# A change to a kernel

A Trainium2 kernel in raw Bass. Each change is traced through the code before it is run; then its result is given, and at the end why.

## The inputs

The reference program's inputs, by name, type and shape:

~~~text
x: float32 [64, 32, 512]
ctx_512: float32 [64, 257, 256]
L0_xattn_Wq: float32 [512, 512]
L0_xattn_Wkv: float32 [1024, 256]
L0_xattn_Wo: float32 [512, 512]
L0_attn_wq: float32 [512, 512]
L0_attn_w_down: float32 [512, 256]
L0_attn_wk_up: float32 [256, 512]
L0_attn_wv_up: float32 [256, 512]
L0_attn_wo: float32 [512, 512]
L0_ffn_Wr: float32 [512, 8]
L0_ffn_W1: float32 [8, 512, 768]
L0_ffn_W2: float32 [8, 768, 512]
L0_ffn_W3: float32 [8, 512, 768]
~~~

## The kernel

This version passes the check below. Parts that the changes do not touch are left out, as marked.

~~~python
from contextlib import ExitStack
import numpy as np
import concourse.bass as bass
from concourse import mybir
from concourse.alu_op_type import AluOpType as ALU
F32 = mybir.dt.float32
F32R = mybir.dt.float32r
I32 = mybir.dt.int32
U32 = mybir.dt.uint32
ACT = mybir.ActivationFunctionType
AX_X = mybir.AxisListType.X
P = 128
# ... lines 13 to 16 left out
def need(eng, sem, value):
    if isinstance(value, int) and value <= 0:
        return
    eng.wait_ge(sem, value)
# ... lines 21 to 56 left out
def cross_attention(nc, ctx0, x_in, ctx_in, Wq, Wkv, Wo, x_res, ident, quad_mask, vlast_dram, ahead):
    n_tile = x_res.shape[1]
# ... lines 59 to 64 left out
    BT = P // HD
# ... lines 66 to 70 left out
    with ExitStack() as ctx:
# ... lines 72 to 88 left out
        waiter = sb("waiter", [P, 1])
# ... lines 90 to 93 left out
        def statistics(dve, i):
            dve.bn_stats(st6[:], x_res[:, i, :]).then_inc(v_ln, 1)
            dve.wait_ge(v_ln, LN * i + 1)
            dve.memset(waiter[:], 0.0)
# ... lines 98 to 100 left out
        def normalise(dve, i):
            need(dve, pe_X, i)
# ... lines 103 to 105 left out
        def rstd_of(pool, i):
            pool.wait_ge(v_ln, LN * i + 3)
            need(pool, v_ln, LN * i)
# ... lines 109 to 230 left out
        pe_Q, pe_OP = sem("pe_Q"), sem("pe_OP")
        a_T, a_K, a_V, a_E, a_PT, a_O = (sem(n) for n in ("a_T", "a_K", "a_V", "a_E", "a_PT", "a_O"))
        a_X, a_Q = sem("a_X"), sem("a_Q")
        v_T, v_K, v_mx, v_N, v_PT, v_PL, v_O = (sem(n) for n in ("v_T", "v_K", "v_mx", "v_N", "v_PT", "v_PL", "v_O"))
        v_R = sem("v_R")
        v_Q, a_Qh, v_OP = sem("v_Q"), sem("a_Qh"), sem("v_OP")
# ... lines 237 to 239 left out
        with nc.Block() as block:
            @block.sync
            def _(sp):
                def body(i, first, last):
                    for j in range(BT):
                        s = BT * i + j
                        need(sp, pe_T, s - BT + 1)
# ... lines 247 to 249 left out
                        need(sp, v_PL, s - BT + 1)
# ... lines 251 to 254 left out
                    if first:
                        ahead(sp)
                peeled(sp, n_tile, body)
            def transpose_z(pe, s, i, j):
                pe.wait_ge(z_got[j], 16 * i + 16)
                for k in range(KL):
                    for c in range(CH):
                        at = (k * CH + c) * P
                        mm = pe.transpose(bank_misc[:, at:at + P], z_in[:, j, c, k * P:(k + 1) * P], ident[:])
                mm.then_inc(pe_T, 1)
            def turn_x(pe, i):
                pe.wait_ge(v_ln, LN * i + 4)
                for k in range(KC):
                    mm = pe.transpose(bank_misc[:, k * P:(k + 1) * P], xn[:, k * P:(k + 1) * P], ident[:])
                mm.then_inc(pe_X, 1)
            def project_q(pe, i):
                pe.wait_ge(a_X, i + 1)
                for m in range(NQ):
                    for k in range(KC):
                        mm = pe.matmul(bank_misc[:, m * P:(m + 1) * P], WqT[:, k, m * P:(m + 1) * P], xnT[:, k, :],
                                       start=(k == 0), stop=(k == KC - 1))
                mm.then_inc(pe_Q, 1)
            @block.tensor
            def _(pe):
                def turn_p(s):
                    need(pe, a_O, s)
                    need(pe, v_O, s)
                    for c in range(CH):
                        pe.wait_ge(v_N, s + 1)
                        for m in range(NQ):
                            mm = pe.transpose(bank_pt[c][:, m * P:(m + 1) * P], Pr[:, m, c * P:(c + 1) * P], ident[:])
                        mm.then_inc(pe_PT, 1)
                def turn_last(s):
                    pe.transpose(bank_o[0:LAST_ROWS, 0:P],
                                 p_last[:].rearrange("p a m -> p (a m)"), ident[:]).then_inc(pe_PL, 1)
                def values(s, j):
                    pe.wait_ge(g_PL, s + 1)
                    pe.matmul(bank_o[:], v_last[:], PL[:].rearrange("a m q -> a (m q)"), start=True, stop=False,
                              skip_group_check=True)
                    pe.wait_ge(a_V, 2 * s + 2)
                    pe.wait_ge(v_PT, s + 1)
                    pe.wait_ge(a_PT, s + 1)
                    for c in range(CH):
                        for m in range(NQ):
                            mm = pe.matmul(bank_o[:, m * P:(m + 1) * P], V[:, j % 2, c, m * P:(m + 1) * P],
                                           PT[:, c, m, :], start=False, stop=(c == CH - 1), skip_group_check=True)
                    mm.then_inc(pe_O, 1)
                def project_o(i):
                    pe.wait_ge(a_OT, i + 1)
                    pe.wait_ge(v_OT, i + 1)
                    for m in range(NQ):
                        mm = product(pe, bank_misc[:], (OT_hi[:, m, :], OT_lo[:, m, :]),
                                     (WoT_hi[:, m, :], WoT_lo[:, m, :]), m == 0, m == NQ - 1)
                    mm.then_inc(pe_OP, 1)
                turn_x(pe, 0)
                project_q(pe, 0)
                pe.wait_ge(a_Q, 1)
                transpose_z(pe, 0, 0, 0)
                def body(i, first, last):
                    for j in range(BT):
                        s = BT * i + j
                        some = not (first and j == 0)
                        pe.wait_ge(a_T, s + 1)
                        pe.wait_ge(v_T, s + 1)
                        for h in range(2):
                            need(pe, a_V, 2 * s + h - 1)
                            for m in (2 * h, 2 * h + 1):
                                for k in range(KL):
                                    mm = product(pe, bank_kv[h][:, (m % 2) * LAST:(m % 2 + 1) * LAST],
                                                 (Wkv_hi[:, k, m * P:(m + 1) * P], Wkv_lo[:, k, m * P:(m + 1) * P]),
                                                 (zT_hi[:, k].rearrange("p c q -> p (c q)"),
                                                  zT_lo[:, k].rearrange("p c q -> p (c q)")),
                                                 k == 0, k == KL - 1)
                            mm.then_inc(pe_K, 1)
                        if some:
                            turn_p(s - 1)
                            turn_last(s - 1)
                        for c in range(CH):
                            pe.wait_ge(a_K, 2 * s + c + 1)
                            pe.wait_ge(v_K, 2 * s + c + 1)
                            for k in range(KL):
# ... lines 336 to 345 stand in the diff
                            pe.wait_ge(v_K, 2 * s + m // 2 + 1)
                            if m < 2:
                                need(pe, a_E, 4 * s + m - 3)
                            elif some:
                                pe.wait_ge(v_PT if m == 2 else a_PT, s)
# ... lines 351 to 375 stand in the diff
                    r = slice(hh * HD, (hh + 1) * HD)
                    src = bank_o[r, :].rearrange("p (m q) -> p m q", m=NQ)[:, :, hh * HD:(hh + 1) * HD]
                    dst = OT[r, :, j * HD:(j + 1) * HD]
                    op = eng.copy(dst, src) if pe_first else eng.tensor_copy(dst, src)
                op.then_inc(done, 1)
            @block.scalar
            def _(act):
                def z_hi(s):
                    act.wait_ge(pe_T, s + 1)
                    act.copy(zT_hi[:].rearrange("p k c q -> p (k c q)"), bank_misc[:]).then_inc(a_T, 1)
                def x_out(i):
                    act.wait_ge(pe_X, i + 1)
                    act.copy(xnT[:].rearrange("p k q -> p (k q)"), bank_misc[:]).then_inc(a_X, 1)
                def q_hi(i):
                    act.wait_ge(pe_Q, i + 1)
                    need(act, v_Q, i)
                    act.mul(Qp[:], bank_misc[:], SCALE).then_inc(a_Q, 1)
                def spread_hi(i):
                    act.wait_ge(a_Q, i + 1)
                    need(act, pe_S, 4 * BT * i)
                    for hh in range(4):
                        r = slice(hh * HD, (hh + 1) * HD)
                        op = act.copy(Q_hi[r, :, :, r], Qp[r, :].rearrange("p (m b t) -> p m b t", m=NQ, b=BT))
                    op.then_inc(a_Qh, 1)
                def pt_out(s):
                    act.wait_ge(pe_PT, 2 * s + 2)
                    act.copy(PT[:, 1].rearrange("p m q -> p (m q)"), bank_pt[1][:]).then_inc(a_PT, 1)
                    act.wait_ge(pe_PL, s + 1)
                    need(act, g_PL, s)
                    act.copy(pl_parts[:], bank_o[0:LAST_ROWS, 0:P]).then_inc(a_PL, 1)
# ... lines 406 to 412 stand in the diff
                    if j == 0:
                        need(act, v_OT, i)
                    own_heads(act, i, j, (0, 1), a_O, True)
                x_out(0)
                q_hi(0)
                spread_hi(0)
                z_hi(0)
                def body(i, first, last):
                    for j in range(BT):
                        s = BT * i + j
                        some = not (first and j == 0)
                        for h in range(2):
# ... lines 425 to 432 stand in the diff
                            pt_out(s - 1)
# ... lines 434 to 441 stand in the diff
                                need(act, pe_PL, s)
# ... lines 443 to 457 stand in the diff
            @block.vector
            def _(dve):
                def z_lo(s):
                    dve.wait_ge(a_T, s + 1)
                    dve.tensor_tensor(zT_lo[:].rearrange("p k c q -> p (k c q)"), bank_misc[:],
                                      zT_hi[:].bitcast(F32).rearrange("p k c q -> p (k c q)"),
                                      ALU.subtract).then_inc(v_T, 1)
                def spread_lo(i):
                    dve.wait_ge(a_Qh, i + 1)
                    for hh in range(4):
                        r = slice(hh * HD, (hh + 1) * HD)
                        op = dve.tensor_tensor(Q_lo[r, :, :, r], Qp[r, :].rearrange("p (m b t) -> p m b t", m=NQ, b=BT),
                                               Q_hi[r, :, :, r].bitcast(F32), ALU.subtract)
                    op.then_inc(v_Q, 1)
                def pt_out(s, i, j):
                    dve.wait_ge(pe_PT, 2 * s + 1)
                    need(dve, pe_O, s)
                    dve.tensor_copy(PT[:, 0].rearrange("p m q -> p (m q)"), bank_pt[0][:]).then_inc(v_PT, 1)
                    dve.wait_ge(vl_got[j], 32 * i + 32)
                    dve.tensor_copy(v_last[:], v_last_in[:, j, :])
                    dve.wait_ge(a_PL, s + 1)
                    low = slice(LO_ROW, LAST_ROWS)
                    dve.tensor_tensor(pl_parts[low, :], bank_o[low, 0:P], pl_parts[low, :].bitcast(F32),
                                      ALU.subtract).then_inc(v_PL, 1)
                def ot_lo(i):
                    dve.wait_ge(a_OT, i + 1)
                    dve.tensor_tensor(OT_lo[:], OT[:], OT_hi[:].bitcast(F32), ALU.subtract).then_inc(v_OT, 1)
                def o_out(s, i, j):
                    dve.wait_ge(pe_O, s + 1)
                    if j == 0:
                        need(dve, v_OT, i)
                    own_heads(dve, i, j, (2, 3), v_O, False)
# ... lines 490 to 502 stand in the diff
                            dve.tensor_tensor(K_lo[:, 2 * h:2 * h + 2, 0:LAST],
# ... lines 504 to 531 stand in the diff
                        need(dve, pe_PL, s)
                        dve.tensor_tensor(p_last[:], Pr[:, :, LAST].unsqueeze(1).to_broadcast([P, LAST_ROWS // NQ, NQ]),
                                          rinv[:].unsqueeze(1).to_broadcast([P, LAST_ROWS // NQ, NQ]), ALU.mult)
# ... lines 535 to 548 stand in the diff
                    pool.wait_ge(v_PL, s + 1)
                    need(pool, pe_O, s)
                    pool.tensor_tensor(PL[:], pl_parts[:].bitcast(F32).unsqueeze(1).to_broadcast([LAST_ROWS, NQ, P]),
                                       quad_mask[:], ALU.mult).then_inc(g_PL, 1)
                def body(i, first, last):
                    for j in range(BT):
                        s = BT * i + j
                        need(pool, pe_S, 4 * s)
                        b = i * BT + j
                        pool.tensor_copy(K_hi[:, :, LAST], Kl_hi[:, :, bass.ds(b, 1)].rearrange("p m o -> p (m o)"))
                        pool.tensor_copy(K_lo[:, :, LAST], Kl_lo[:, :, bass.ds(b, 1)].rearrange("p m o -> p (m o)")
                                         ).then_inc(g_K, 1)
                        if not (first and j == 0):
                            mask_last(s - 1)
                        if j == 1 and not last:
                            rstd_of(pool, i + 1)
                peeled(pool, n_tile, body)
                mask_last(BT * n_tile - 1)
class Steps:
    def __init__(self, sem, names):
        self.sem, self.names, self.next = sem, names.split(), 0
    def done(self, op, name):
        assert self.names[self.next] == name, (name, self.names[self.next])
        self.next = (self.next + 1) % len(self.names)
        return op.then_inc(self.sem, 1)
    def wait(self, eng, i, name):
        need(eng, self.sem, len(self.names) * i + self.names.index(name) + 1)
def statistics(dve, steps, i, suffix, x, st6, mv, waiter):
    dve.memset(waiter[:], 0.0)
    steps.done(dve.bn_stats(st6[:], x), "stats" + suffix)
    steps.wait(dve, i, "stats" + suffix)
    dve.memset(waiter[:], 0.0)
    steps.done(dve.bn_aggr(mv[:], st6[:]), "aggr" + suffix)
    steps.wait(dve, i, "aggr" + suffix)
    steps.done(dve.tensor_scalar(mv[:, 1:2], mv[:, 1:2], EPS, None, ALU.add), "eps" + suffix)
def normalise(dve, steps, pool_steps, i, suffix, x, mv, rstd, out):
    pool_steps.wait(dve, i, "rstd" + suffix)
    steps.done(dve.tensor_scalar(out[:], x, mv[:, 0:1], rstd[:], ALU.subtract, ALU.mult), "xn" + suffix)
def self_attention_and_routing(nc, wq, w_down, wk_up, wv_up, wo, Wr, rope, x_res, ident, xs_dram,
                               gate_w, row_all, pick_all, count, region, Tlen):
    n_tile, C = x_res.shape[1], x_res.shape[2]
    E = Wr.shape[1]
    L = w_down.shape[1]
    KC, KL, NQ, HD, BT = C // P, L // P, C // P, 32, P // Tlen
    NH = C // HD
    SCALE = HD ** -0.5
    assert HD == Tlen
    with ExitStack() as ctx:
        def sb(name, shape, dt=F32):
            return ctx.enter_context(nc.sbuf_tensor(name, shape, dt))
        def steps(name, names):
            return Steps(ctx.enter_context(nc.semaphore(name)), names)
        Wq, Wdown = sb("sa_wq", [P, KC, C]), sb("sa_down", [P, KC, L])
        Wk, Wv, Wo = sb("sa_wk", [P, KL, C]), sb("sa_wv", [P, KL, C]), sb("sa_wo", [P, KC, C])
        Wg = sb("sa_wr", [P, KC, E])
        rope_t = sb("rope_t", [P, 2, HD])
        below = sb("below", [P, P])
        ones = sb("ones", [P, P])
        rank8 = sb("rank8", [P, E])
        start8 = sb("start8", [P, E])
        mhalf = sb("sa_mhalf", [P, 1])
        xn, xnT = sb("sa_xn", [P, C]), sb("sa_xnT", [P, KC, P])
        latT = sb("latT", [P, KL, P])
        tq1, tq2, tk1, tk2 = (sb(n, [P, C]) for n in ("tq1", "tq2", "tk1", "tk2"))
        qr, kr = sb("qr", [P, C]), sb("kr", [P, C])
        Vt = sb("Vt", [P, C])
        Qd = sb("Qd", [P, NQ, BT, P])
        KT = sb("sa_KT", [P, NQ, P])
        Ex, Pm = sb("Ex", [P, NQ * BT, Tlen]), sb("Pm", [P, NQ, P])
        mx, sm, ri = sb("mx", [P, NQ * BT]), sb("sm", [P, NQ * BT]), sb("ri", [P, NQ * BT])
        PTd = sb("PTd", [P, NQ, BT, P])
        OT = sb("sa_OT", [P, NQ, P])
        xn2, xn2T = sb("xn2", [P, C]), sb("xn2T", [P, KC, P])
        st6, mv, rstd = sb("sa_st6", [P, 6]), sb("sa_mv", [P, 2]), sb("sa_rstd", [P, 1])
        st6b, mvb, rstdb = sb("sb_st6", [P, 6]), sb("sb_mv", [P, 2]), sb("sb_rstd", [P, 1])
        waiter, carrier = sb("sa_waiter", [P, 1]), sb("sa_carrier", [P, 1])
        lg, cand = sb("lg", [P, E]), sb("cand", [P, E])
        oh = sb("oh", [P, 2, E])
        best, top = sb("best", [P, 2]), sb("top", [P, 2])
        both, dest = sb("both", [P, E]), sb("dest", [P, E])
        prod, posf = sb("prod", [P, 2, E]), sb("posf", [P, 2])
        idx = sb("idx", [P, 2], U32)
        dl, ex = sb("dl", [P, 1]), sb("ex", [P, 2])
        bank = [ctx.enter_context(nc.psum_tensor(f"sa_bank{i}", [P, 512], F32)) for i in range(8)]
        w_got = ctx.enter_context(nc.semaphore("sa_w_got"))
        c_set = ctx.enter_context(nc.semaphore("sa_c_set"))
        sent = ctx.enter_context(nc.semaphore("rows_sent"))
        pA, aA = steps("pA", "XT Q lat K V"), steps("aA", "xnT latT V")
        vL, gL = steps("vL", "stats aggr eps xn"), steps("gL", "rstd")
        vA, gA = steps("vA", "q k"), steps("gA", "qr kr")
        pB, aB, vB = steps("pB", "QT KT S"), steps("aB", "q kt exp"), steps("vB", "q mx sub sum rec prob")
        pC, pO, pD = steps("pC", "PT PV0 PV1 PV2 PV3"), steps("pO", "OP"), steps("pD", "XT2 G R")
        aC, aD = steps("aC", "pt ov0 ov1 ov2 ov3"), steps("aD", "xt2 ew")
        vC = steps("vC", "pt ov0 ov1 ov2 ov3 add")
        vD = steps("vD", "stats2 aggr2 eps2 xn2 lg top0 eq0 best0 oh0 less top1 eq1 best1 oh1 both dl e1 w0 w1 "
                         "dest prod pos idx cnt")
        gD = steps("gD", "rstd2")
        n_w = 7
# ... lines 647 to 655 left out
        with nc.Block() as block:
# ... lines 657 to 843 left out
            def _(dve):
                def A_stats(i):
                    statistics(dve, vL, i, "", x_res[:, i, :], st6, mv, waiter)
# ... lines 847 to 868 left out
                def D_stats(i):
                    statistics(dve, vD, i, "2", x_res[:, i, :], st6b, mvb, waiter)
                def D_norm(i):
                    need(dve, sent, 32 * i)
# ... lines 873 to 891 left out
                def D_place(i):
# ... lines 893 to 905 left out
                    need(dve, sent, 32 * i)
# ... lines 907 to 1012 left out
def tile_table(nc, xs_dram, count, row_all, pick_all, table, pos_all, E, n_work, rows, region, most):
    with ExitStack() as ctx:
# ... lines 1015 to 1026 left out
        ek, first, used, d1, d2, d3 = (sb(n, [P, n_work]) for n in ("t_ek", "t_first", "t_used", "t_d1", "t_d2", "t_d3"))
# ... lines 1028 to 1033 left out
        with nc.Block() as block:
# ... lines 1035 to 1045 left out
            def _(dve):
# ... lines 1047 to 1065 left out
                chain(dve.tensor_reduce(first[:], pastv[:], AX_X, ALU.max))
                chain(dve.tensor_scalar(used[:], ek[:], float(E), None, ALU.is_lt))
                chain(dve.tensor_tensor(d1[:], ks[:], first[:], ALU.subtract))
# ... lines 1069 to 1092 left out
def experts(nc, W1, W3, W2, xs_dram, ys_dram, table, n_work, rows, ident):
# ... lines 1094 to 1100 left out
    with ExitStack() as ctx:
# ... lines 1102 to 1130 left out
        with nc.Block() as block:
            @block.sync
            def _(sp):
# ... lines 1134 to 1149 left out
                def body(k, first, last):
                    load(k)
                    if not first:
# ... lines 1153 to 1157 left out
            def _(pe):
# ... lines 1159 to 1194 left out
                def body(k, first, last):
                    for j in range(NH):
                        if j == NH - 1 and not last:
# ... lines 1198 to 1206 left out
            def _(act):
# ... lines 1208 to 1223 left out
                def body(k, first, last):
                    for j in range(NH):
# ... lines 1226 to 1231 left out
                        if j == NH - 1 and not last:
                            x_hi(k + 1)
                        for ahead, c, q in when.get(j, ()):
                            if not (ahead and last):
                                split(k + ahead, c, q)
                    pM.wait(act, k, f"Y{NH - 1}")
                    need(act, y_put, 16 * k)
                    aM.done(act.copy(ysb[:, 0, :], bank_y[0][:]), "y")
                    if not last:
# ... lines 1241 to 1244 left out
            def _(dve):
# ... lines 1246 to 1259 left out
                def body(k, first, last):
                    for j in range(NH):
# ... lines 1262 to 1272 left out
                        if j == NH - 1 and not last:
                            x_lo(k + 1)
                        for ahead, c, q in when.get(j, ()):
                            if not (ahead and last):
                                split(k + ahead, c, q)
                    pM.wait(dve, k, f"Y{NH - 1}")
                    need(dve, y_put, 16 * k)
                    vM.done(dve.tensor_copy(ysb[:, 1, :], bank_y[1][:]), "y")
                    if not last:
# ... lines 1282 to 1284 left out
def combine(nc, x_res, ys_dram, gate_w, pos_all, out):
    n_tile, C = x_res.shape[1], x_res.shape[2]
    U = 4
    with ExitStack() as ctx:
# ... lines 1289 to 1301 left out
        with nc.Block() as block:
            @block.gpsimd
            def _(pool):
                pool.memset(one[:], 1.0).then_inc(c_set, 1)
                pool.wait_ge(c_set, 1)
                def body(g, first, last):
                    for u in range(U):
                        pool.wait_ge(v_idx, U * g + u + 1)
                        vS.wait(pool, g - 1, f"b{u}")
                        need(pool, carried, U * g + u)
# ... lines 1312 to 1318 left out
            def _(dve):
                def body(g, first, last):
                    for u in range(U):
                        need(dve, got[u], 32 * g)
                        i = U * g + u
                        dve.tensor_copy(idx[:, u, :], pos_all[:, i, :]).then_inc(v_idx, 1)
                    for u in range(U):
                        i = U * g + u
                        dve.wait_ge(got[u], 32 * g + 32)
                        need(dve, put[u], 16 * g)
# ... lines 1329 to 1335 left out
            def _(sp):
                def body(g, first, last):
# ... lines 1338 to 1348 left out
    n_tile = n_tok // P
# ... lines 1350 to 1391 left out
~~~

## The check

Each version is built for the chip and then run in the instruction-level simulator with its race detector on. The run must end, and the outputs must be finite and agree with the reference within bounds. A version can fail by a data race, a semaphore race, a deadlock, NaN or inf, wrong values, a read of memory that it has not written, or a refusal by the build. The simulator fills memory that was never written with NaN and refuses most reads of bytes that still belong to an earlier tile.

## Change 1, to the kernel above

~~~diff
--- before.py
+++ after.py
@@ -336,10 +336,14 @@
                                 mm = product(pe, bank_kv[c][:], (zT_hi[:, k, c, :], zT_lo[:, k, c, :]),
                                              (Wkv_hi[:, k, C:2 * C], Wkv_lo[:, k, C:2 * C]), k == 0, k == KL - 1)
                             mm.then_inc(pe_V, 1)
-                        if j == 1 and not first:
-                            project_o(i - 1)
-                        if j == 2 and not last:
-                            turn_x(pe, i + 1)
+                        if not (last and j == BT - 1):
+                            if j == 0 and not first:
+                                pe.wait_ge(v_OP, i)
+                            if j == 2 and not last:
+                                pe.wait_ge(a_X, i + 2)
+                            if j == 3:
+                                pe.wait_ge(a_Q, i + 2)
+                            transpose_z(pe, s + 1, i + (j + 1) // BT, (j + 1) % BT)
                         pe.wait_ge(v_Q, i + 1)
                         pe.wait_ge(g_K, s + 1)
                         for m in range(NQ):
@@ -351,25 +355,23 @@
                             mm = product(pe, bank_s[m][:, 0:KW], (Q_hi[:, m, j, :], Q_lo[:, m, j, :]),
                                          (K_hi[:, m, :], K_lo[:, m, :]), True, True)
                             mm.then_inc(pe_S, 1)
-                        if not (last and j == BT - 1):
-                            if j == BT - 1:
-                                pe.wait_ge(a_Q, i + 2)
-                            if j == 1 and not first:
-                                pe.wait_ge(v_OP, i)
-                            if j == 2 and not last:
-                                pe.wait_ge(a_X, i + 2)
-                            transpose_z(pe, s + 1, i + (j + 1) // BT, (j + 1) % BT)
                         if some:
                             values(s - 1, (j - 1) % BT)
+                        if j > 0 and not (last and j < 3):
+                            pe.wait_ge(a_T, s + 1 if last else s + 2)
+                            pe.wait_ge(v_T, s + 1 if last else s + 2)
+                        if j == 1 and not last:
+                            turn_x(pe, i + 1)
                         if j == 2 and not last:
-                            pe.wait_ge(a_T, s + 2)
-                            pe.wait_ge(v_T, s + 2)
                             project_q(pe, i + 1)
+                        if j == 3 and not first:
+                            project_o(i - 1)
                 peeled(pe, n_tile, body)
                 s_end = BT * n_tile
                 turn_p(s_end - 1)
                 turn_last(s_end - 1)
                 values(s_end - 1, BT - 1)
+                pe.wait_ge(v_OP, n_tile)
                 project_o(n_tile - 1)
             def own_heads(eng, i, j, hhs, done, pe_first):
                 for hh in hhs:
@@ -406,7 +408,6 @@
                 def ot_hi(i):
                     act.wait_ge(a_O, BT * i + BT)
                     act.wait_ge(v_O, BT * i + BT)
-                    need(act, pe_OP, i)
                     act.copy(OT_hi[:], OT[:]).then_inc(a_OT, 1)
                 def o_out(s, i, j):
                     act.wait_ge(pe_O, s + 1)
@@ -425,8 +426,6 @@
                             act.wait_ge(pe_K, 2 * s + h + 1)
                             act.copy(K_hi[:, 2 * h:2 * h + 2, 0:LAST],
                                      bank_kv[h][:].rearrange("p (m q) -> p m q", m=2)).then_inc(a_K, 1)
-                            if h == 0 and not (first and j < 2):
-                                o_out(s - 2, i if j > 1 else i - 1, (j - 2) % BT)
                         if j == 1 and not first:
                             ot_hi(i - 1)
                         if some:
@@ -434,8 +433,8 @@
                         for c in range(CH):
                             act.wait_ge(pe_V, 2 * s + c + 1)
                             act.copy(V[:, j % 2, c, :], bank_kv[c][:]).then_inc(a_V, 1)
-                        if j == 2 and not last:
-                            x_out(i + 1)
+                        if not (last and j == BT - 1):
+                            z_hi(s + 1)
                         for m in range(NQ):
                             act.wait_ge(v_mx, 4 * s + m + 1)
                             if m == 0:
@@ -443,15 +442,16 @@
                                 need(act, v_R, s)
                             act.activation(Pr[:, m, 0:NK], bank_s[m][:, 0:NK], ACT.Exp, bias=nmax[:, m:m + 1],
                                            scale=1.0, accum_out=rsum[:, m:m + 1]).then_inc(a_E, 1)
-                        if not (last and j == BT - 1):
-                            z_hi(s + 1)
+                        if j == BT - 1 and not last:
+                            spread_hi(i + 1)
+                        if some:
+                            o_out(s - 1, i if j else i - 1, (j - 1) % BT)
+                        if j == 1 and not last:
+                            x_out(i + 1)
                         if j == 2 and not last:
                             q_hi(i + 1)
-                        if j == BT - 1 and not last:
-                            spread_hi(i + 1)
                 peeled(act, n_tile, body)
                 s_end = BT * n_tile
-                o_out(s_end - 2, n_tile - 1, BT - 2)
                 pt_out(s_end - 1)
                 o_out(s_end - 1, n_tile - 1, BT - 1)
                 ot_hi(n_tile - 1)
@@ -490,13 +490,14 @@
                 def add_residual(i):
                     dve.wait_ge(pe_OP, i + 1)
                     dve.tensor_tensor(x_res[:, i, :], bank_misc[:], x_res[:, i, :], ALU.add).then_inc(v_OP, 1)
+                dve.memset(waiter[:], 0.0).then_inc(v_OP, 1)
                 spread_lo(0)
                 z_lo(0)
                 def body(i, first, last):
                     for j in range(BT):
                         s = BT * i + j
                         some = not (first and j == 0)
-                        if j == 2 and not last:
+                        if j == 1 and not last:
                             normalise(dve, i + 1)
                         for h in range(2):
                             dve.wait_ge(a_K, 2 * s + h + 1)
@@ -504,28 +505,22 @@
                                               bank_kv[h][:].rearrange("p (m q) -> p m q", m=2),
                                               K_hi[:, 2 * h:2 * h + 2, 0:LAST].bitcast(F32),
                                               ALU.subtract).then_inc(v_K, 1)
-                            if h == 0 and not (first and j < 2):
-                                o_out(s - 2, i if j > 1 else i - 1, (j - 2) % BT)
                         if j == 1 and not first:
                             ot_lo(i - 1)
                         if some:
                             pt_out(s - 1, i if j else i - 1, (j - 1) % BT)
-                        if j == 0 and not first:
-                            spread_lo(i)
-                        if j == 1 and not last:
+                        if j == 0 and not last:
                             if first:
                                 dve.wait_ge(x_rest, 16)
                             statistics(dve, i + 1)
-                        if j == 1 and not first:
-                            add_residual(i - 1)
                         for m in range(NQ):
                             dve.wait_ge(pe_S, 4 * s + m + 1)
                             if m == 0:
                                 need(dve, a_E, 4 * s)
                             dve.tensor_reduce(nmax[:, m:m + 1], bank_s[m][:, 0:NK], AX_X, ALU.max,
                                               negate=True).then_inc(v_mx, 1)
-                        if not (last and j == BT - 1):
-                            z_lo(s + 1)
+                            if m == 1 and not (last and j == BT - 1):
+                                z_lo(s + 1)
                         dve.wait_ge(a_E, 4 * s + 4)
                         dve.reciprocal(rinv[:], rsum[:]).then_inc(v_R, 1)
                         dve.wait_ge(v_R, s + 1)
@@ -535,14 +530,19 @@
                         for m in range(NQ):
                             op = dve.tensor_scalar(Pr[:, m, 0:LAST], Pr[:, m, 0:LAST], rinv[:, m:m + 1], None, ALU.mult)
                         op.then_inc(v_N, 1)
+                        if some:
+                            o_out(s - 1, i if j else i - 1, (j - 1) % BT)
+                        if j == BT - 1 and not last:
+                            spread_lo(i + 1)
+                        if j == BT - 1 and not first:
+                            add_residual(i - 1)
                 peeled(dve, n_tile, body)
                 s_end = BT * n_tile
-                o_out(s_end - 2, n_tile - 1, BT - 2)
                 pt_out(s_end - 1, n_tile - 1, BT - 1)
                 o_out(s_end - 1, n_tile - 1, BT - 1)
                 ot_lo(n_tile - 1)
                 add_residual(n_tile - 1)
-                dve.wait_ge(v_OP, n_tile)
+                dve.wait_ge(v_OP, n_tile + 1)
             @block.gpsimd
             def _(pool):
                 def mask_last(s):
~~~

### Trace

1. Diff in order.
 - PE after V matmuls: `project_o`/`turn_x` calls leave; `transpose_z(s + 1)` comes before S, with waits on `v_OP`, `a_X`, `a_Q`. Touches `bank_misc`.
 - PE after S: the old transpose leaves; after `values`, waits on `a_T`/`v_T`, then `turn_x` (j=1), `project_q` (j=2), `project_o(i - 1)` (j=3). Tail: a wait on `v_OP`.
 - ACT: `need(act, pe_OP, i)` leaves `ot_hi`; `o_out(s - 2)` becomes `o_out(s - 1)` at the trip's end; `z_hi` precedes the Exps; `x_out` moves to j=1; `spread_hi` is reordered.
 - DVE: a memset adds one to `v_OP`; `normalise` moves from j=2 to j=1; `statistics` from j=1 to j=0; `z_lo` goes after the m=1 reduce; `o_out`, `spread_lo`, `add_residual` go to the trip's end; the final wait is n_tile + 1.
 - Pool: no hunk alters a line; `mask_last` appears only as context.

2. Count of `v_OP`. The memset makes it 1, and `add_residual(t)` makes it t + 2. PE at j=0 of tile i waits for i, meaning `add_residual(i - 2)`. The last `project_o` issued by then is `project_o(i - 2)`, at j=3 of tile i-1. For i=1 the value is 1, met by the memset, and no `project_o` has run. The tail waits for n_tile, which is `add_residual(n_tile - 2)`. The final n_tile + 1 matches. All increments are on DVE, whose queue is strict FIFO by the Trainium skill's PSUM page. The counts agree.

3. `bank_misc` rotation. Does `transpose_z(s + 1)` overwrite tile s before it is read? The trip opens with `pe.wait_ge(a_T, s + 1)` and `pe.wait_ge(v_T, s + 1)`, so both readers are through. At j=1, `turn_x` follows waits for s + 2; at j=2 the transpose waits `a_X` at i + 2, given by `x_out(i + 1)` at the end of ACT's j=1. At j=3 it waits `a_Q` at i + 2, from `q_hi(i + 1)`. In the last tile at j=3 no transpose follows, so waiting s + 1 before `project_o` is enough. The bank is ordered.

4. `zT_hi` rewritten early: `z_hi(s + 1)` waits `pe_T` at s + 2, whose transpose follows the V matmuls of s on PE. MATMULs start and complete in program order by the Trainium skill's PSUM page, so the reads are over.

5. The removed `need(act, pe_OP, i)`. `ot_hi(i - 1)` runs at ACT's j=1 of tile i, after waiting `pe_K` at 2s + h + 1 with s = 4i + 1. Those K matmuls come after `project_o(i - 2)`, which was issued at j=3 of tile i-1. At the end, `pt_out(s_end - 1)` waits `pe_PT` from `turn_p`, again after `project_o(n_tile - 2)`. `OT_lo` follows through `a_OT`. The removed wait is replaced by PE order.

6. `bank_o`: `turn_p(s - 1)` needs `a_O` and `v_O` at s - 1, from `o_out(s - 2)`, now at the end of trip s - 1. `values(s - 1)` is issued in trip s before the engines reach `o_out(s - 1)`. No circle here.

7. The moved `normalise`. What does it need, and who supplies that? It reads the normalisation statistics of tile i + 1, including the reciprocal deviation made by `rstd_of(pool, i + 1)`. That function waits `v_ln` at LN*(i+1) + 3, which `statistics` supplies, now at DVE's j=0. That half of the move is in order. The other half is the pool's own place in its queue: `if j == 1 and not last: rstd_of(pool, i + 1)`, unchanged.

8. What stands ahead of `rstd_of` on the pool at tile 0, j=1, s=1? First `need(pool, pe_S, 4)`: S of trip 0, which can complete. Then the two `K_hi`/`K_lo` copies. Then `if not (first and j == 0): mask_last(s - 1)`, which is `mask_last(0)`. Its printed line is `pool.wait_ge(v_PL, s + 1)`, so `v_PL` >= 1. The pool queue is in order, so `rstd_of(pool, 1)` is reached only after that.

9. Who raises `v_PL` to 1? Only DVE's `pt_out(0, ...)`, in its final subtract with `.then_inc(v_PL, 1)`. In DVE's trip s=0 `some` is false, so `pt_out(0)` is called in trip s=1, j=1. The new head of that trip is `if j == 1 and not last: normalise(dve, i + 1)`, ahead of the `K_lo` subtracts and ahead of `pt_out(s - 1, ...)`.

10. The circle at tile 0, j=1: DVE stands in `normalise(1)` for the pool's rstd; the pool stands in `mask_last(0)` for `v_PL` >= 1; `v_PL` comes from DVE's `pt_out(0)`, behind `normalise(1)`. Before the change `normalise` was at j=2, after `pt_out(0)` at j=1, so `mask_last(0)` and `rstd_of(1)` could finish first.

11. Does `normalise` really wait for rstd? Lines 103 to 105, with the rest of its body, are left out, as is the signal inside `rstd_of`. The sibling `normalise` shows `pool_steps.wait(dve, i, "rstd" + suffix)` and subtracts and multiplies by `rstd[:]`; a cross-engine value must be waited on for the old version to pass the race detector, as j=2 on DVE is not otherwise held behind `rstd_of`. Could another path give DVE an early rstd? No other printed call for tile i + 1 exists. Were the wait absent, the read would be an unordered one instead.

12. Does the rest escape? PE's `turn_p(0)` can run, but ACT's `pt_out(0)` leads only to `a_PL`, and nothing but DVE raises `v_PL`. PE's trip 1 also waits `v_K`, which DVE gives after `normalise`. Everything stops. The circle needs a tile that is not last, so n_tile above 1; the body's `last` branches and the `x_rest` wait point to several tiles.

13. Weighing: the bank and count changes hold; the move of `normalise` ahead of `pt_out` while `rstd_of` stays behind `mask_last` closes a circle on every schedule in the first tile. The expected first failure is a deadlock; a race on `rstd` is the lesser possibility, only if the hidden wait is missing.

Verdict before the run: it deadlocks (chance of passing: 4 in 100).

### Result

The version deadlocked.

~~~text
DeadlockException: Deadlock detected!
simulate(): machine quiescent with 27 timeline(s) still parked — deadlock:
  core 0 I-1834: parked on SemWait { wait: SyncWait { sync_type: semaphore, id: 125, ant_name: Some("pe_V"), wait_mode: sem_ge_imm, wait_value: Some(3), wait_reg: None }, receive_overhead_ns: 8 }
  core 0 I-2313: parked on SemWait { wait: SyncWait { sync_type: semaphore, id: 102, ant_name: Some("g_ln"), wait_mode: sem_ge_imm, wait_value: Some(2), wait_reg: None }, receive_overhead_ns: 7 }
  core 0 I-2858: parked on SemWait { wait: SyncWait { sync_type: semaphore, id: 145, ant_name: Some("v_PL"), wait_mode: sem_ge_imm, wait_value: Some(1), wait_reg: None }, receive_overhead_ns: 35 }
[cut]
~~~

## Trying a fix

Step 10 found this circle: `g_ln` >= 2 is likely the hidden wait of `normalise(1)`, and `v_PL` >= 1 is `mask_last(0)`; `pe_V` >= 3, ACT's at s=1, merely starves. The message is cut. Calling `rstd_of` before `mask_last` keeps the early `normalise`.

~~~diff
--- before.py
+++ after.py
@@ -559,8 +559,8 @@
                         pool.tensor_copy(K_lo[:, :, LAST], Kl_lo[:, :, bass.ds(b, 1)].rearrange("p m o -> p (m o)")
                                          ).then_inc(g_K, 1)
+                        if j == 1 and not last:
+                            rstd_of(pool, i + 1)
                         if not (first and j == 0):
                             mask_last(s - 1)
-                        if j == 1 and not last:
-                            rstd_of(pool, i + 1)
                 peeled(pool, n_tile, body)
                 mask_last(BT * n_tile - 1)
~~~

At j=1 the pool then waits only for S of the previous trip and for `statistics(i + 1)`, which DVE issues at j=0, so `normalise` gets its value and `pt_out` can raise `v_PL`. No semaphore count changes. The PE, ACT and DVE orders around `bank_misc`, `bank_o` and `OT` close in the printed lines. The remaining risk is a race in left-out lines or in the later trips that the deadlock hid. Chance of passing: 85 in 100.

The patched version passed the check.

The run confirms that the ring is gone and that no second fault showed behind it; the patched version was not run on a chip. The patch cures the fault and keeps the whole change. It gives up only the old pool order: at j=1 `mask_last(s - 1)` now stands behind `rstd_of(pool, i + 1)`. The forecast's "waits only" also rests on the left-out rest of `rstd_of`.

## Why change 1 failed

Each engine's stream passes its waits in order, so a producer is only as early as the waits ahead of it in its own queue. Here the wait ahead was that of `mask_last(0)` on `v_PL`, which stood before `rstd_of` on the pool. Before the change `normalise` stood at j=2, after `pt_out(0)` at j=1, so the same pool order was harmless. A chip would hang too (not run).

The trace in hindsight. Steps 8 to 10 decided it. One slip, step 12: "ACT's `pt_out(0)` leads only to `a_PL`". It also raises `a_PT` to 1; this frees nothing, since `values(0)` waits for `g_PL` first and PE is stopped earlier on `v_K`. Steps 7 and 11 rested on left-out lines for the rstd wait; the message names no engine for the parked `g_ln` >= 2, but moving `rstd_of` alone ended the deadlock, which settles that doubt, and the race alternative falls.

To carry over. When a consumer's wait is moved earlier in one engine's stream, read what stands ahead of its producer in the other engine's stream, and check that none of those waits is met only by work behind the moved line.
